# A change to a kernel

A Trainium2 kernel in raw Bass. Each change is traced through the code before it is run; then its result is given, and at the end why.

## The inputs

The reference program's inputs, by name, type and shape:

~~~text
x: float32 [3125, 64]
src: int32 [103125]
dst: int32 [103125]
edge_attr_16: float32 [103125, 16]
edge_attr_64: float32 [103125, 64]
edge_attr_9: float32 [103125, 9]
L0_gnn_W_in: float32 [64, 128]
L0_gnn_b_in: float32 [128]
L0_gnn_eW1: float32 [4, 256, 64]
L0_gnn_eb1: float32 [4, 64]
L0_gnn_eW2: float32 [4, 64, 64]
L0_gnn_eb2: float32 [4, 64]
L0_gnn_nW1: float32 [4, 192, 128]
L0_gnn_nb1: float32 [4, 128]
L0_gnn_nW2: float32 [4, 128, 128]
L0_gnn_nb2: float32 [4, 128]
L0_gnn_W_out: float32 [128, 64]
L0_gnn_b_out: float32 [64]
L1_gnn_Wq: float32 [64, 128]
L1_gnn_Cqk: float32 [64, 9, 128]
L1_gnn_Cv: float32 [64, 9, 128]
L1_gnn_k_w1: float32 [64, 64]
L1_gnn_k_b1: float32 [64]
L1_gnn_k_w2: float32 [64, 128]
L1_gnn_k_b2: float32 [128]
L1_gnn_v_w1: float32 [64, 64]
L1_gnn_v_b1: float32 [64]
L1_gnn_v_w2: float32 [64, 128]
L1_gnn_v_b2: float32 [128]
L1_gnn_W_out: float32 [128, 64]
L1_gnn_W_self: float32 [64, 64]
L1_gnn_gamma: float32 [64]
L1_gnn_beta: float32 [64]
L2_gnn_W1: float32 [144, 64]
L2_gnn_b1: float32 [64]
L2_gnn_W2: float32 [64, 64]
L2_gnn_b2: float32 [64]
L2_gnn_W3: float32 [128, 64]
L2_gnn_b3: float32 [64]
~~~

## The kernel

This version passes the check below. Parts that the changes do not touch are left out, as marked.

~~~python
from contextlib import ExitStack
import concourse.bass as bass
from concourse import mybir
ALU = mybir.AluOpType
ACT = mybir.ActivationFunctionType
AX = mybir.AxisListType
F32 = mybir.dt.float32
BF16 = mybir.dt.bfloat16
I32 = mybir.dt.int32
P = 128
N = 3125
NE = 103125
NB = -(-N // P)
NPAD = NB * P
W = 8
EC = -(-NE // P)
# ... lines 17 to 23 left out
GT = 4
GE = GT * P
PER = {"s": 1, "d": 1}
TILES = {o: groups(PER[o]) * PER[o] for o in "sd"}
G = TILES["d"] // GT
D = 64
HID = 128
LAYERS = 4
AHEAD = 4
CH = 5
CHN = CH * P
HALF = CHN // 2
NCH = NB // CH
BIG = 1.0e30
NOKEY = 255
A, S = 16, 9
H, HD = 8, 16
# ... lines 41 to 43 left out
FD = F_NODE + 1
WD = OKV + FD
CHUNK = -(-TILES["d"] // (2 * (LAYERS - 1) * GT)) * GT
# ... lines 47 to 50 left out
EC8 = -(-EC // W) * W
KQ = 16
# ... lines 53 to 58 stand in the diff
        self.n = 0
    def at(self, ins, by=1):
        self.n += by
        ins.then_inc(self.sem, by)
class Turn:
    def __init__(self, n, unroll, t, j, fixed):
        self.n, self.u, self.t, self.j, self.fixed = n, unroll, t, j, fixed
    def live(self, s):
        return not self.fixed or 0 <= self.t - s < self.n
    def has(self, s, lag):
        return not self.fixed or self.t - s - lag >= 0
    def i(self, s):
        return self.t - s if self.fixed else self.t * self.u + (self.j - s)
    def buf(self, s, n=2):
        return (self.j - s) % n
    def uses(self, s, n=2):
        return (self.t - s) // n + 1 if self.fixed else self.t * (self.u // n) + (self.j - s) // n + 1
def turns(eng, n, depth, lead, body, unroll=2):
# ... lines 77 to 89 left out
def build(nc, x_in, src_in, dst_in, ea16, ea64, ea9, L0_W_in, L0_b_in, L0_eW1, L0_eb1, L0_eW2, L0_eb2, L0_nW1,
# ... lines 91 to 93 left out
    with ExitStack() as ctx:
        signals = {}
        def sig(name):
            if name not in signals:
                signals[name] = Signal(nc, ctx, name)
            return signals[name]
        def sb(name, shape, dt=F32):
            return ctx.enter_context(nc.sbuf_tensor(name, shape, dt))
        def dram(name, shape, dt=F32):
            return nc.dram_tensor(name, shape, dt, kind="Internal").ap()
        PS = ctx.enter_context(nc.psum_tensor("psum", [P, 8 * 512], F32))
        bank = [PS[:, b * 512:(b + 1) * 512] for b in range(8)]
        pe, dve, act, pool, sp = nc.tensor, nc.vector, nc.scalar, nc.gpsimd, nc.sync
        done = sig("dve_step")
        loaded = sig("loaded")
        def join():
            nc.all_engine_barrier()
        def meet():
            nc.multi_engine_barrier([mybir.EngineType.PE, mybir.EngineType.DVE, mybir.EngineType.Activation, mybir.EngineType.SP])
        def step(ins):
            done.at(ins)
            dve.wait_ge(done.sem, done.n)
# ... lines 116 to 121 left out
        ident = sb("ident", [P, P])
        lane = sb("lane", [P, 1])
        node_iota = sb("node_iota", [P, P])
        ones = sb("ones", [P, P])
        before = sb("before", [P, P])
# ... lines 127 to 130 left out
        shT = dram("shT", [S, TILES["d"] * P])
        nodeT = dram("nodeT", [1 + TILES["d"] * P])
# ... lines 133 to 138 stand in the diff
            iota_done.at(pool.iota(lane[:], [[0, 1]], base=0, channel_multiplier=1, allow_small_or_imprecise_dtypes=True))
        def constants_dve():
# ... lines 141 to 151 left out
        def split_bias(row3, parts3, work):
            hi, mid, low, left = work
# ... lines 154 to 160 left out
        slots, keyrow, gidx, key, blk = {}, {}, {}, {}, {}
# ... lines 162 to 167 left out
        xn = sb("xn", [P, NB, D])
        xT = sb("xT", [D, NPAD])
        xc = sb("xc", [P, CH * D])
        xr = dram("xr", [NPAD, D])
        sq = sb("sq", [P, NB, D])
# ... lines 173 to 176 left out
        ptab = sb("ptab", [P, NB * D])
# ... lines 178 to 194 left out
        def tmp(name, shape, dt=F32):
            return pre.enter_context(nc.sbuf_tensor(name, shape, dt))
# ... lines 197 to 212 stand in the diff
        pattern = tmp("pattern", [P, WD])
        tile_ends = tmp("tile_ends", [1, NB], I32)
        table = tmp("table", [P, TILES["s"], 2])
# ... lines 216 to 218 left out
        cnt = tmp("cnt", [P, NB])
        first = tmp("first", [P, NB])
        itot = tmp("itot", [P, NB], I32)
        ngr = tmp("ngr", [P, NB])
        gend = tmp("gend", [P, NB])
        hit = tmp("hit", [P, 7, NB])
# ... lines 225 to 230 stand in the diff
        kvw2 = tmp("kvw2", [P, OKV])
        kvb2r = tmp("kvb2r", [3, OKV])
        kvb2 = tmp("kvb2", [3, OKV], BF16)
        kvb2w = split_work("kvb2w", OKV, tmp)
        hi8, lo8, node8, pos8 = bucket8, pos8, onesw8, rank8
# ... lines 236 to 238 left out
        def ts(name, shape, dt=F32):
            return sorting.enter_context(nc.sbuf_tensor(name, shape, dt))
# ... lines 241 to 451 left out
            def turn(k):
                if k.live(0):
                    if k.has(0, 2):
                        dve.wait_ge(counted.sem, counted.n + k.i(0) - 1)
                    digits_of(k, 0)
# ... lines 457 to 461 left out
            def turn(k):
                if k.live(0):
                    i, j = k.i(0), k.buf(0)
                    pe.wait_ge(digits.sem, digits.n + i + 1)
                    pe.nop(nofuse=True)
                    for t in range(W):
                        ins = pe.matmul(bank[3][:, 0:NB], oh_lo[j][:, t, :], oh_hi[j][:, t, :], start=False, stop=True, skip_group_check=True)
                    ins.then_inc(counted.sem, 1)
# ... lines 470 to 479 left out
            def turn(k):
                if k.live(0):
                    i, j = k.i(0), k.buf(0)
                    if k.has(0, 2):
                        sp.wait_ge(turned_lo.sem, turned_lo.n + i - 1)
                        sp.nop(nofuse=True)
                    sp.dma_start(lo_bc[j][:], lorow[bass.ds(i * (W * P), W * P)].partition_broadcast(P)).then_inc(lo_in[j].sem, 16)
                    if k.has(0, 2):
                        sp.wait_ge(tie_set.sem, tie_set.n + i - 1)
                        sp.nop(nofuse=True)
                    sp.dma_start(node_bc[j][:], noderow[bass.ds(i * (W * P), W * P)].partition_broadcast(P)).then_inc(node_in[j].sem, 16)
# ... lines 491 to 518 left out
            def turn(k):
                if k.live(1):
                    i, j = k.i(1), k.buf(1)
                    act.wait_ge(prefixed.sem, prefixed.n + i + 1)
                    if k.has(1, 2):
                        act.wait_ge(gathered.sem, gathered.n + i - 1)
                    act.copy(snap[j][:], bank[4][:, 0:(W + 1) * NB]).then_inc(snapped.sem, 1)
# ... lines 526 to 791 left out
        def features_sp(g):
# ... lines 793 to 797 left out
            for to, in_ in ((sh_in[j], ea9), (attr_in[j], ea16)):
                for p0, p1 in WHOLE:
                    feats_in[j].at(sp.dma_start(to[p0:p1, :, :].rearrange("p c f -> p (c f)"),
                                                in_[p0 * EC:p1 * EC, :].rearrange("(p c) f -> p c f", c=EC)[:, c0:c0 + FC, :].rearrange("p c f -> p (c f)")), 16)
                if tail > 0:
# ... lines 803 to 808 stand in the diff
            for j in range(2):
# ... lines 810 to 816 left out
        def keys_pe(o, at):
            pe.wait_ge(done.sem, at)
# ... lines 819 to 840 left out
        def factor_pe():
            pe.wait_ge(done.sem, biases_split)
            pe.wait_ge(weights_in.sem, weights_in.n)
# ... lines 844 to 849 stand in the diff
                    pe.wait_ge(e_relu.sem, e_relu.n + i + 1)
# ... lines 851 to 874 left out
        def factor_act():
# ... lines 876 to 878 left out
            def turn(k):
# ... lines 880 to 892 left out
                if k.live(5):
                    i, j = k.i(5), k.buf(5, AHEAD)
                    lo = 2 + 4 * k.buf(5)
# ... lines 896 to 929 left out
        keys_dve("s", keyt)
# ... lines 931 to 938 stand in the diff
            e_loaded[j].n += 16 * sum(loads[j::AHEAD])
# ... lines 940 to 945 left out
        def net_buffers(of):
            stack = ctx.enter_context(ExitStack())
            def nb(name, shape, dt=F32):
                return stack.enter_context(nc.sbuf_tensor(f"{name}_{of}", shape, dt))
# ... lines 950 to 952 left out
        net, gi, gx, msg, h1, pre_s, aggT, ohs = net_buffers("l0")
        chunks = ctx.enter_context(ExitStack())
        chunk = [chunks.enter_context(nc.sbuf_tensor(f"chunk{j}", [P, CHUNK, FD], F32)) for j in range(2)]
        turnedc = [chunks.enter_context(nc.sbuf_tensor(f"turnedc{j}", [GT * FD, CHUNK // GT * P], F32)) for j in range(2)]
        qst_b = chunks.enter_context(nc.sbuf_tensor("qst_b", [P, CH, D], F32))
        def edge_messages(o, local, feature=None, opening={}):
# ... lines 959 to 961 left out
            gi_set, oht_set, oh_set, local_done, pre_done, pre_turned, silu1, second, silu2, summed, added = (sig(x) for x in names)
            keys_in = [sig(f"keys_in{j}") for j in range(2)]
            rows_in = [sig(f"rows_in{j}") for j in range(AHEAD)]
# ... lines 965 to 984 left out
                def turn(k):
                    if k.live(0):
                        i, j = k.i(0), k.buf(0, AHEAD)
                        pool.wait_ge(gi_set.sem, gi_set.n + i + 1)
                        if k.has(0, AHEAD):
                            pool.wait_ge(pre_done.sem, pre_done.n + i - (AHEAD - 1))
                        pool.nop(nofuse=True)
                        for c_ in range(W):
                            pool.indirect_dma_start(gx[j][:, c_, :], None, xr, bass.IndirectOffsetOnAxis(ap=gi[j][:, c_:c_ + 1], axis=0)).then_inc(rows_in[j].sem, 16)
                turns(pool, n, depth, lead, turn, AHEAD)
            def messages_pe():
                def turn(k):
# ... lines 997 to 1023 left out
                    if k.live(4):
# ... lines 1025 to 1030 left out
                        for q in range(GT):
                            ins = pe.matmul(bank[2][:, q * P:(q + 1) * P], h1[:, q * P:(q + 1) * P], w2[:], start=False, stop=True,
                                            skip_group_check=True)
# ... lines 1034 to 1046 left out
            def messages_act():
                def turn(k):
# ... lines 1049 to 1056 left out
                    if feature and k.live(3):
# ... lines 1058 to 1061 left out
                        act.copy(feT[:], bank[4][0:4 * FD, 0:2 * P]).then_inc(fe_kept.sem, 1)
                    if k.live(4):
                        i, j = k.i(4), k.buf(4)
                        act.wait_ge(second.sem, second.n + i + 1)
                        if k.has(4, 2):
                            act.wait_ge(summed.sem, summed.n + i - 1)
                        act.activation(msg[j][:], bank[2][:, :], ACT.Silu).then_inc(silu2.sem, 1)
# ... lines 1069 to 1074 stand in the diff
                            dve.wait_ge(rows_in[j].sem, rows_in[j].n + (k.uses(0, AHEAD) - 1) * (16 * W))
                        dve.tensor_copy(gi[j][:], gidx[o][:, bass.ds(i * W, W)]).then_inc(gi_set.sem, 1)
                    if k.live(3):
                        i, j = k.i(3), k.buf(3)
                        dve.wait_ge(keys_in[j].sem, keys_in[j].n + k.uses(3) * 16)
                        if k.has(3, 1):
                            dve.wait_ge(local_done.sem, local_done.n + i)
                        dve.tensor_scalar(oht[:], kr[j][:], lane[:, 0:1], None, ALU.is_equal).then_inc(oht_set.sem, 1)
                    if k.live(5):
                        i, j = k.i(5), k.buf(5)
                        if k.has(5, 2):
                            dve.wait_ge(summed.sem, summed.n + i - 1)
# ... lines 1087 to 1111 left out
            part_added = sig("part_added")
# ... lines 1113 to 1137 left out
        def blocks_of(eng, o, i, tiles=W):
            ng = tiles // PER[o]
            return nc.values_load_multi_w_load_instructions(
                blk[o][0:1, bass.ds(i * ng, ng)], engines=[eng.engine], min_val=0, max_val=NB - 1,
                skip_runtime_bounds_check_because="each counts those of the NB - 1 inner block ends that lie at or before its group")[1]
# ... lines 1143 to 1344 left out
        def features_out_sp(l):
            sp.wait_ge(chunk_kept.sem, chunk_kept.n)
            sp.nop(nofuse=True)
            for h in range(2):
                t0, w = chunk_part(l, h)
                to = shT[:, t0 * P:(t0 + w) * P].rearrange("s (g t e) -> s t g e", t=GT, e=P)
                rows_out.at(sp.dma_start(slot_rows[:, t0 * FD:(t0 + w) * FD], chunk[h][:, 0:w, :].rearrange("p t r -> p (t r)")), 16)
                to_n = nodeT[1 + t0 * P:1 + (t0 + w) * P].rearrange("(a g t e) -> a t g e", a=1, t=GT, e=P)
                for t in range(GT):
                    features_out.at(sp.dma_start(to_n[:, t, :, :], turnedc[h][t * FD + F_NODE:t * FD + F_NODE + 1, 0:w // GT * P].rearrange("s (g e) -> s g e", e=P)), 16)
                    features_out.at(sp.dma_start(to[:, t, :, :], turnedc[h][t * FD + F_SH:t * FD + F_SH + S, 0:w // GT * P].rearrange("s (g e) -> s g e", e=P)), 16)
# ... lines 1356 to 1361 stand in the diff
            layer(l)
        chunks.close()
# ... lines 1364 to 1366 left out
        def t1(name, shape, dt=F32):
            return ctx1.enter_context(nc.sbuf_tensor(name, shape, dt))
# ... lines 1369 to 1399 left out
        def weights2_sp():
# ... lines 1401 to 1405 left out
            for k in range(2):
                loaded.at(sp.dma_start(w2[k * D:(k + 1) * D, k * D:(k + 1) * D], L2_W2), 16)
            loaded.at(sp.dma_start(b2r[:], L2_b2.partition_broadcast(3)), 16)
# ... lines 1409 to 1420 stand in the diff
        sp.wait_ge(loaded.sem, loaded.n)
        sp.wait_ge(features_out.sem, features_out.n)
        sp.wait_ge(rows_out.sem, rows_out.n)
        sp.nop(nofuse=True)
# ... lines 1425 to 1506 left out
        depth1, lead1 = 4, 7
# ... lines 1508 to 1510 left out
        def logits_sp():
            def turn(k):
                if k.live(0):
                    i, j = k.i(0), k.buf(0)
                    upto(sp, "oht1_set", k, 0, 2)
                    sp.nop(nofuse=True)
                    sp.dma_start(kr[j][:, 0:GE], keyrow["d"][bass.ds(i * GE, GE)].partition_broadcast(P)).then_inc(keys_in1[j].sem, 16)
                    upto(sp, "xa_set", k, 0, 2)
                    sp.nop(nofuse=True)
                    for s_ in range(S - 1):
                        sp.dma_start(shb[j][s_ % 2 * D:(s_ % 2 + 1) * D, s_ // 2, :],
                                     shT[s_:s_ + 1, bass.ds(i * GE, GE)].rearrange("a n -> (a n)").partition_broadcast(D)).then_inc(feat_in1[j].sem, 16)
            turns(sp, G, depth1, lead1, turn, AHEAD)
        def logits_pool():
            def turn(k):
                if k.live(0):
                    i, j, r = k.i(0), k.buf(0), k.buf(0, AHEAD)
                    upto(pool, "gi1_set", k, 0)
                    upto(pool, "turned1", k, 0, AHEAD)
                    upto(pool, "gx_read", k, 0, AHEAD)
# ... lines 1531 to 1537 stand in the diff
                    j, p = k.buf(3), t // 2
# ... lines 1539 to 1666 left out
        for j in range(2):
            keys_in1[j].n += 16 * (G // 2)
            wrows_in[j].n += 16 * (G // 2)
            feat_in1[j].n += 16 * (S - 1) * (G // 2)
# ... lines 1671 to 1677 stand in the diff
            return loop3.enter_context(nc.sbuf_tensor(name, shape, dt))
# ... lines 1679 to 1760 left out
        def exp_act():
            act.wait_ge(less_set.sem, less_set.n + MQ // 4)
            for c in range(4):
                part_ = attall[:, c * TILES["d"] * H // 4:(c + 1) * TILES["d"] * H // 4]
# ... lines 1765 to 1784 left out
        exp_act()
# ... lines 1786 to 1792 stand in the diff
        dve.memset(acc_odd[:], 0.0)
        loop2 = ExitStack()
        def t3(name, shape, dt=F32):
            return loop2.enter_context(nc.sbuf_tensor(name, shape, dt))
        v_in = [t3(f"v_in{j}", [P, W, H * HD]) for j in range(AHEAD)]
        msg1 = [t3(f"amsg{j}", [P, W, AW]) for j in range(2)]
# ... lines 1799 to 1805 stand in the diff
        acc_set = sig("part_added")
# ... lines 1807 to 1811 left out
        def sums_sp():
            def turn(k):
                if k.live(0):
                    i, r = k.i(0), k.buf(0, AHEAD)
                    upto(sp, "msg_set", k, 0, AHEAD)
                    sp.nop(nofuse=True)
                    sp.dma_start(v_in[r][:].rearrange("p t f -> p (t f)"), vtab[:, bass.ds(i * (W * H * HD), W * H * HD)]).then_inc(v_here[r].sem, 16)
            turns(sp, G2, depth2, lead2, turn, AHEAD)
        def sums_pe():
            def turn(k):
                if k.live(2):
                    i, j = k.i(2), k.buf(2)
                    upto(pe, "oh1_set", k, 2)
                    upto(pe, "msg_set", k, 2)
                    upto(pe, "exs", k, 2)
                    if k.has(2, 2):
                        pe.wait_ge(acc_set.sem, acc_set.n + (i - 1) * W)
                    pe.nop(nofuse=True)
                    for t in range(W):
                        ins = pe.matmul(psum_of(j, t), ohs2[j][:, t, :], msg1[j][:, t, :], start=True, stop=True)
                    ins.then_inc(s1["summed1"].sem, 1)
            turns(pe, G2, depth2, lead2, turn, AHEAD)
        def sums_act():
            def turn(k):
                if k.live(1):
                    i, j = k.i(1), k.buf(1)
                    upto(act, "summed1", k, 1, 2)
                    act.nop(nofuse=True)
                    act.copy(msg1[j][:, :, 0:H * (HD + 1)].rearrange("p t (h d) -> p t h d", h=H)[:, :, :, HD],
                             attall[:, bass.ds(i * (W * H), W * H)].rearrange("p (t h) -> p t h", h=H)).then_inc(s1["exs"].sem, 1)
# ... lines 1842 to 1872 left out
            s1[x].n += G2
# ... lines 1874 to 1880 stand in the diff
        upd, updT = hcur, z1T
# ... lines 1882 to 1919 left out
        def update1_act():
            for i in range(NCH):
# ... lines 1922 to 1924 left out
                act.copy(updT[:], PS[:, 0:CHN]).then_inc(evicted.sem, 1)
        update1_dve()
        update1_pe()
# ... lines 1928 to 1934 stand in the diff
        by_f = "p b f -> p f b"
        all_summed = sig("all_summed")
        step(dve.tensor_reduce(part[:], att_o[:].rearrange(by_f), AX.X, ALU.add))
        pe.wait_ge(done.sem, done.n)
# ... lines 1939 to 1945 left out
        pe.wait_ge(done.sem, done.n)
# ... lines 1947 to 1959 left out
        net, gi, gx, msg, h1, pre_s, aggT, ohs = net_buffers("l2")
        fe = [sb(f"fe{j}", [P, W * FD]) for j in range(2)]
        feT = sb("feT", [4 * FD, 2 * P])
# ... lines 1963 to 1974 stand in the diff
            sd_done.at(act.activation(dinv[:], dinv[:], ACT.Sqrt))
# ... lines 1976 to 1978 left out
        def gather_p_features(i):
            bl = blocks_of(pe, "d", i)
            for c_ in range(2):
                for half in range(2):
                    at = (2 * c_ + half) * P
                    pe.matmul(bank[0][:, at:at + P], feT[:, c_ * P:(c_ + 1) * P], w1e[half],
                              start=at == 0, stop=True, skip_group_check=True)
            for t in range(W):
# ... lines 1987 to 1993 stand in the diff
            def bias(i):
                dve.wait_ge(product.sem, product.n + i + 1)
                dve.tensor_tensor(qs[i % 2][:], bank[i % 2][:, 0:CH * D].rearrange("p (b f) -> p b f", f=D),
                                  b3[:].unsqueeze(1).broadcast_to([P, CH, D]), ALU.add).then_inc(biased.sem, 1)
# ... lines 1998 to 2021 left out
        update2_act()
# ... lines 2023 to 2106 stand in the diff
        result.at(sp.dma_start(out[(NB - 1) * P:N, :], xn[0:N - (NB - 1) * P, NB - 1, :]), 16)
        sp.wait_ge(result.sem, result.n)
        sp.nop(nofuse=True)
# ... lines 2110 to 2130 left out
~~~

## The check

Each version is built for the chip and then run in the instruction-level simulator with its race detector on. The run must end, and the outputs must be finite and agree with the reference within bounds. A version can fail by a data race, a semaphore race, a deadlock, NaN or inf, wrong values, a read of memory that it has not written, or a refusal by the build. The simulator fills memory that was never written with NaN and refuses most reads of bytes that still belong to an earlier tile.

## Change 1, to the kernel above

~~~diff
--- before.py
+++ after.py
@@ -53,6 +53,15 @@
 MQ = TILES["d"] // KQ
 LQ = MQ * P
 assert MQ * KQ == TILES["d"] and KQ * H == P
+TW = TILES["s"]
+PT = (NE + NB * NB * (P - 1)) // P
+PT = -(-PT // W) * W
+NG16 = TW // (2 * W)
+EMPTY = float(NOKEY * P + P - 1)
+COUNT_AT, RANK_AT = 46, 120
+LAG = 10
+SIDE = 2
+assert NG16 * 2 * W == TW
 class Signal:
     def __init__(self, nc, ctx, name):
         self.sem = ctx.enter_context(nc.semaphore("s_" + name))
@@ -133,6 +142,9 @@
         lorow = dram("lorow", [EC8 * P], BF16)
         noderow = dram("noderow", [EC8 * P])
         xr2 = dram("xr2", [NPAD, XW])
+        pair_slots = dram("pair_slots", [PT * P, 1])
+        pair_blk = dram("pair_blk", [PT])
+        pair_row = sb("pair_row", [P, TW], I32)
         iota_done = sig("iota")
         def constants_pool():
             iota_done.at(pool.iota(node_iota[:], [[1, P]], base=0, channel_multiplier=0, allow_small_or_imprecise_dtypes=True))
@@ -197,16 +209,18 @@
         NG = EC // FC
         src = tmp("src", [P, EC], I32)
         dst = tmp("dst", [P, EC], I32)
-        bucket8 = tmp("bucket", [P, EC8])
+        bucket8 = tmp("bucket", [P, TW])
         bucket = bucket8[:, 0:EC]
-        member = tmp("member", [P, EC])
-        onesw8 = tmp("onesw", [P, EC8])
+        member_w = tmp("member", [P, TW])
+        member = member_w[:, 0:EC]
+        onesw8 = tmp("onesw", [P, TW])
         onesw = onesw8[:, 0:EC]
-        rank8 = tmp("rank", [P, EC8])
+        rank8 = tmp("rank", [P, TW])
         rank = rank8[:, 0:EC]
-        pos8 = tmp("pos", [P, EC8])
+        pos8 = tmp("pos", [P, TW])
         pos = pos8[:, 0:EC]
-        ibuf = tmp("ibuf", [P, EC], I32)
+        ibuf_w = tmp("ibuf", [P, TW], I32)
+        ibuf = ibuf_w[:, 0:EC]
         row = {o: tmp(f"row_{o}", [P, EC], I32) for o in "sd"}
         rec_s = tmp("rec_s", [P, EC, 2])
         low_d = tmp("low_d", [P, EC], I32)
@@ -225,6 +239,8 @@
         gb = tmp("gb", [P, 7])
         gcol = tmp("gcol", [P, 7])
         keyt = tmp("keyt", [P, 8 * P], BF16)
+        before_b = tmp("before_b", [P, P], BF16)
+        ones_b = tmp("ones_b", [P, 1], BF16)
         EW = 4
         kvw1 = tmp("kvw1", [D, 2 * D])
         kvb1 = tmp("kvb1", [P, 1])
@@ -803,6 +819,173 @@
                     feats_in[j].at(sp.dma_start(
                         to[P - 1:P, 0:tail, :].rearrange("a c f -> a (c f)"),
                         in_[(P - 1) * EC + c0:(P - 1) * EC + c0 + tail, :].rearrange("(a c) f -> a (c f)", a=1)), 16)
+        hot_set, pair_step, diag_set, pair_picked = sig("hot_set"), sig("pair_step"), sig("diag_set"), sig("pair_picked")
+        pair_counted, pair_sums, pair_ranked, pair_out = sig("pair_counted"), sig("pair_sums"), sig("pair_ranked"), sig("pair_out")
+        hot_room = sq[:].rearrange("p b f -> p (b f)")
+        rec_flat, table_flat = rec_s[:].rearrange("p c r -> p (c r)"), table[:].rearrange("p t r -> p (t r)")
+        tile_no, upto_tile, prod = rec_flat[0:NB, 0:PT], table_flat[0:NB, 0:PT], table_flat[:, 0:2 * W * NB]
+        tile_blk, of_tile, sums_t = node8[0:NB, :], rank8[0:NB, :], member_w[0:NB, :]
+        pair_base = lo8[0:NB, :]
+        base_T, pair_ends = hit[0:NB, 0, :], hit[0:NB, 1, :]
+        spread_ps = PS[0:NB, 4 * 512:4 * 512 + TW]
+        def hot(u, n):
+            lo = u % (16 // n) * n * W * NB // 2
+            return hot_room[:, lo:lo + n * W * NB // 2].bitcast(BF16).rearrange("p (t b) -> p t b", b=NB)
+        def diag(u):
+            lo = u % 6 * 2 * W * NB
+            return rec_flat[0:NB, lo:lo + 2 * W * NB] if u % 6 < 4 else table_flat[0:NB, lo - 6 * W * NB:lo - 4 * W * NB]
+        def pairs_step(ins):
+            pair_step.at(ins)
+            dve.wait_ge(pair_step.sem, pair_step.n)
+        def pairs_dve(i):
+            if i == COUNT_AT - 1:
+                step(dve.tensor_scalar(ibuf_w[:], gidx["s"][:], 7, None, ALU.logical_shift_right))
+                dve.tensor_copy(before_b[:], before[:])
+                dve.memset(ones_b[:], 1.0)
+                dve.tensor_copy(rank8[0:1, :], blk["s"][0:1, 0:TW])
+                step(dve.tensor_scalar(member_w[:], key["s"][:], float(NOKEY), float(P), ALU.is_ge, ALU.mult))
+                step(dve.tensor_tensor(hi8[:], member_w[:], ibuf_w[:], ALU.add))
+            u = i - COUNT_AT
+            if 0 <= u < NG16 // 2:
+                if u >= 4:
+                    dve.wait_ge(pair_counted.sem, u - 3)
+                hot_set.at(dve.tensor_tensor(hot(u, 4), node_iota[:, 0:NB].unsqueeze(1).broadcast_to([P, 4 * W, NB]),
+                                             hi8[:, u * 4 * W:(u + 1) * 4 * W].unsqueeze(2).broadcast_to([P, 4 * W, NB]), ALU.is_equal))
+            if i == 76:
+                dve.wait_ge(pair_counted.sem, NG16 // 2)
+                pairs_step(dve.tensor_copy(sums_t, spread_ps))
+            if i == 82:
+                dve.wait_ge(pair_sums.sem, 1)
+                step(dve.tensor_copy(tile_blk, spread_ps))
+                dve.tensor_scalar(of_tile, tile_blk, lane[0:NB, 0:1], None, ALU.is_equal)
+                dve.memset(table_flat[0:NB, TW:TW + 1], 0.0)
+                step(dve.tensor_tensor(table_flat[0:NB, TW + 1:2 * TW], tile_blk[:, 1:TW], tile_blk[:, 0:TW - 1], ALU.is_equal))
+            if i == 83:
+                step(dve.tensor_tensor_scan(pair_base, table_flat[0:NB, TW:2 * TW], sums_t, 0.0, ALU.mult, ALU.add))
+                step(dve.tensor_tensor(pair_base, pair_base, sums_t, ALU.subtract))
+            if 84 <= i < 93:
+                for b in range((i - 84) * 3, min((i - 83) * 3, NB)):
+                    step(dve.scalar_tensor_tensor(table_flat[0:NB, 0:TW], tile_blk, float(b), sums_t, ALU.is_equal, ALU.mult,
+                                                  accum_out=cnt[0:NB, b:b + 1]))
+            if i == 93:
+                step(dve.tensor_scalar(itot[0:NB, :], cnt[0:NB, :], float(P - 1), None, ALU.add))
+                step(dve.tensor_scalar(itot[0:NB, :], itot[0:NB, :], 7, None, ALU.logical_shift_right))
+                step(dve.tensor_copy(ngr[0:NB, :], itot[0:NB, :]))
+                step(dve.tensor_tensor_scan(gend[0:NB, :], ones[0:NB, 0:NB], ngr[0:NB, :], 0.0, ALU.mult, ALU.add))
+                pairs_step(dve.tensor_tensor(first[0:NB, :], gend[0:NB, :], ngr[0:NB, :], ALU.subtract))
+            if i == 98:
+                step(dve.memset(upto_tile, 1.0))
+                step(dve.tensor_tensor_scan(tile_no, upto_tile, upto_tile, -1.0, ALU.mult, ALU.add))
+            if i == 99:
+                dve.wait_ge(pair_sums.sem, 2)
+                step(dve.tensor_copy(gb[0:NB, 0:1], bank[4][0:NB, 0:1]))
+                step(dve.tensor_scalar(first[0:NB, :], first[0:NB, :], gb[0:NB, 0:1], None, ALU.add))
+                step(dve.tensor_tensor(pair_ends, first[0:NB, :], ngr[0:NB, :], ALU.add))
+                pairs_step(dve.tensor_scalar(first[0:NB, :], first[0:NB, :], float(P), None, ALU.mult))
+            if i == 105:
+                dve.wait_ge(pair_sums.sem, 3)
+                pairs_step(dve.tensor_copy(base_T, bank[4][0:NB, 32:32 + NB]))
+            if i == 111:
+                dve.wait_ge(pair_sums.sem, 4)
+                pairs_step(dve.tensor_tensor(pair_base, pair_base, spread_ps, ALU.add))
+            if i == 100:
+                step(dve.tensor_scalar(upto_tile, tile_no, pair_ends[:, 0:1], None, ALU.is_ge))
+            if 100 <= i < 113:
+                for b in range(max(2 * (i - 100), 1), min(2 * (i - 99), NB)):
+                    step(dve.scalar_tensor_tensor(upto_tile, tile_no, pair_ends[:, b:b + 1], upto_tile, ALU.is_ge, ALU.add))
+            if i == 113:
+                step(dve.tensor_scalar(tile_no, upto_tile, float(NB), None, ALU.is_ge))
+                pairs_step(dve.scalar_tensor_tensor(upto_tile, tile_no, float(1024 - NB), upto_tile, ALU.mult, ALU.add))
+            if i == 119:
+                dve.wait_ge(pair_sums.sem, 5)
+                dve.tensor_scalar(member_w[0:1, 0:512], bank[4][0:1, :], float((NB - 1) * 1025), None, ALU.min)
+                pairs_step(dve.tensor_scalar(node8[0:1, 0:512], bank[5][0:1, :], float((NB - 1) * 1025), None, ALU.min))
+            if i == 124:
+                dve.wait_ge(pair_sums.sem, 6)
+                pairs_step(dve.tensor_scalar(rank8[0:1, 0:PT - 1024], bank[4][0:1, 0:PT - 1024], float((NB - 1) * 1025), None, ALU.min))
+            u = i - RANK_AT - 8
+            if 0 <= u < NG16:
+                dve.wait_ge(pair_ranked.sem, u + 1)
+                step(dve.tensor_tensor(prod.rearrange("p (t b) -> p t b", b=NB), bank[4 + u % 2][:, 0:2 * W * NB].rearrange("p (t b) -> p t b", b=NB),
+                                       hot(u, 2), ALU.mult))
+                pair_picked.at(dve.tensor_reduce(hi8[:, u * 2 * W:(u + 1) * 2 * W], prod.rearrange("p (t b) -> p t b", b=NB), AX.X, ALU.add))
+                dve.wait_ge(pair_picked.sem, pair_picked.n)
+            u = i - RANK_AT
+            if 0 <= u < NG16:
+                hot_set.at(dve.tensor_tensor(hot(u, 2), node_iota[:, 0:NB].unsqueeze(1).broadcast_to([P, 2 * W, NB]),
+                                             hi8[:, u * 2 * W:(u + 1) * 2 * W].unsqueeze(2).broadcast_to([P, 2 * W, NB]), ALU.is_equal))
+                if u >= 6:
+                    dve.wait_ge(pair_ranked.sem, u - 5)
+                diag_set.at(dve.tensor_tensor(diag(u).rearrange("p (t b) -> p t b", b=NB), ident[0:NB, 0:NB].unsqueeze(1).broadcast_to([NB, 2 * W, NB]),
+                                              pair_base[:, u * 2 * W:(u + 1) * 2 * W].unsqueeze(2).broadcast_to([NB, 2 * W, NB]), ALU.mult))
+            if i == RANK_AT + 8 + NG16:
+                step(dve.tensor_copy(ibuf_w[:], hi8[:]))
+                step(dve.tensor_scalar(pair_row[:], ibuf_w[:], P - 1, None, ALU.bitwise_and))
+                step(dve.tensor_scalar(ibuf_w[:], ibuf_w[:], 7, None, ALU.logical_shift_right))
+            if i == RANK_AT + 9 + NG16:
+                step(dve.scalar_tensor_tensor(lo8[:], pair_row[:], float(PT), ibuf_w[:], ALU.mult, ALU.add))
+                step(dve.tensor_scalar(hi8[:], key["s"][:], float(NOKEY), float(2 * PT * P), ALU.is_ge, ALU.mult))
+                step(dve.tensor_tensor(pair_row[:], lo8[:], hi8[:], ALU.add))
+                pairs_step(dve.memset(rec_flat[:, 0:PT], EMPTY))
+        def pairs_pe(t):
+            u = t - COUNT_AT - LAG
+            if 0 <= u < NG16 // 2:
+                pe.wait_ge(hot_set.sem, u + 1)
+                pe.nop(nofuse=True)
+                for k in range(4 * W):
+                    c = u * 4 * W + k
+                    ins = pe.matmul(spread_ps[:, c:c + 1], hot(u, 4)[:, k, :], ones_b[:], start=True, stop=True, skip_group_check=True)
+                pair_counted.at(ins)
+            if t == 76 + LAG:
+                pe.wait_ge(pair_step.sem, 1)
+                pe.nop(nofuse=True)
+                for lo, hi in ((0, 512), (512, TW)):
+                    ins = pe.matmul(spread_ps[:, lo:hi], ones[0:1, 0:NB], rank8[0:1, lo:hi], start=True, stop=True)
+                pair_sums.at(ins)
+            if t == 93 + LAG:
+                pe.wait_ge(pair_step.sem, 2)
+                pe.nop(nofuse=True)
+                pair_sums.at(pe.matmul(bank[4][0:NB, 0:1], before[0:NB, 0:NB], gend[0:NB, NB - 1:NB], start=True, stop=True))
+            if t == 99 + LAG:
+                pe.wait_ge(pair_step.sem, 3)
+                pe.nop(nofuse=True)
+                pair_sums.at(pe.transpose(bank[4][0:NB, 32:32 + NB], first[0:NB, :], ident[0:NB, 0:NB]))
+            if t == 105 + LAG:
+                pe.wait_ge(pair_step.sem, 4)
+                pe.nop(nofuse=True)
+                for lo, hi in ((0, 512), (512, TW)):
+                    ins = pe.matmul(spread_ps[:, lo:hi], base_T, of_tile[:, lo:hi], start=True, stop=True)
+                pair_sums.at(ins)
+            if t == 113 + LAG:
+                pe.wait_ge(pair_step.sem, 6)
+                pe.nop(nofuse=True)
+                for h in range(2):
+                    ins = pe.matmul(bank[4 + h][0:1, :], ones[0:NB, 0:1], upto_tile[:, h * 512:(h + 1) * 512], start=True, stop=True)
+                pair_sums.at(ins)
+            if t == 119 + LAG:
+                pe.wait_ge(pair_step.sem, 7)
+                pe.nop(nofuse=True)
+                pair_sums.at(pe.matmul(bank[4][0:1, 0:PT - 1024], ones[0:NB, 0:1], upto_tile[:, 1024:PT], start=True, stop=True))
+            u = t - RANK_AT - LAG
+            if 0 <= u < NG16:
+                pe.wait_ge(hot_set.sem, NG16 // 2 + u + 1)
+                pe.wait_ge(diag_set.sem, u + 1)
+                pe.wait_ge(pair_step.sem, 8)
+                if u >= 2:
+                    pe.wait_ge(pair_picked.sem, u - 1)
+                pe.nop(nofuse=True)
+                to = bank[4 + u % 2][:, 0:2 * W * NB]
+                pe.matmul(to, before_b[:], hot(u, 2).rearrange("p t b -> p (t b)"), start=True, stop=True, skip_group_check=True)
+                pair_ranked.at(pe.matmul(to, ones[0:NB, :], diag(u), start=False, stop=True, skip_group_check=True))
+        def pairs_sp():
+            sp.wait_ge(pair_step.sem, 8)
+            sp.nop(nofuse=True)
+            for lo, from_ in ((0, member_w), (512, node8), (1024, rank8)):
+                w = min(512, PT - lo)
+                pair_out.at(sp.dma_start(pair_blk[lo:lo + w].rearrange("(a n) -> a n", a=1), from_[0:1, 0:w]), 16)
+            sp.wait_ge(pair_step.sem, 9)
+            sp.nop(nofuse=True)
+            pair_out.at(sp.dma_start(pair_slots.rearrange("(p t) r -> p (t r)", p=P), rec_flat[:, 0:PT]), 16)
         whole, left = TILES["s"] // P, TILES["s"] % P
         table_in, keys_turned, keys_copied, keys_out = sig("table_in"), sig("keys_turned"), sig("keys_copied"), sig("keys_out")
         def table_s_sp():
@@ -844,6 +1027,7 @@
             def turn(k):
                 if k.t == keys_at:
                     keys_pe("s", table_kept)
+                pairs_pe(k.t)
                 if k.live(5):
                     i, j = k.i(5), k.buf(5)
                     lo = 2 + 4 * j
@@ -931,8 +1115,10 @@
         keys_sp("s", keyt)
         for g in range(8, NG):
             features_sp(g)
+        pairs_sp()
         for i in range(records_at, nf):
             records_dve(i)
+            pairs_dve(i)
         for x in namesf:
             sig(x).n += nf
         for j in range(AHEAD):
@@ -1069,6 +1255,8 @@
                 turns(act, n, depth, lead, turn, AHEAD)
             def messages_dve():
                 def turn(k):
+                    if k.fixed and k.t == 7 and "dve" in opening:
+                        opening["dve"]()
                     if k.live(0):
                         i, j = k.i(0), k.buf(0, AHEAD)
                         if k.has(0, AHEAD):
@@ -1356,6 +1544,7 @@
         def scatters_end():
             for j in range(AHEAD):
                 sp.wait_ge(e_gone[j].sem, e_gone[j].n)
+            sp.wait_ge(pair_out.sem, pair_out.n)
             sp.nop(nofuse=True)
         scatters_end()
         for l in range(LAYERS):
@@ -1409,12 +1598,25 @@
             loaded.at(sp.dma_start(w3a, L2_W3[0:D, :]), 16)
             loaded.at(sp.dma_start(w3b, L2_W3[D:2 * D, :]), 16)
             loaded.at(sp.dma_start(b3[:], rows(L2_b3)), 16)
+        pair_set, pair_gone = sig("pair_set"), [sig(f"pair_gone{j}") for j in range(2)]
+        def pair_values_dve():
+            step(dve.tensor_scalar(gidx["s"][:], gidx["s"][:], P - 1, None, ALU.bitwise_and))
+            pair_set.at(dve.scalar_tensor_tensor(key["s"][:], key["s"][:], float(P), gidx["s"][:], ALU.mult, ALU.add))
+        def pair_scatter_pool(c):
+            j = c % 2
+            if c >= 16:
+                pool.wait_ge(pair_gone[j].sem, 16 * (c // 2 - 7))
+                pool.nop(nofuse=True)
+            pair_gone[j].at(pool.indirect_dma_start(
+                pair_slots, bass.IndirectOffsetOnAxis(ap=pair_row[:, c:c + 1], axis=0), key["s"][:, c:c + 1], None,
+                bounds_check=PT * P - 1, oob_is_err=False), 16)
         weights1_act()
         weights1_sp()
         keyt_d = kr[0]
         keys_pe("d", done.n)
         layernorm(xn)
         x_rows_sp()
+        pair_values_dve()
         keys_dve("d", keyt_d)
         keys_sp("d", keyt_d)
         transpose_nodes(xn, xT)
@@ -1531,7 +1733,12 @@
                     pool.nop(nofuse=True)
                     for t in range(GT):
                         pool.indirect_dma_start(gx2[r][:, t, :], None, xr2, bass.IndirectOffsetOnAxis(ap=gi1[j][:, t:t + 1], axis=0)).then_inc(rows_in1[r].sem, 16)
-            turns(pool, G, depth1, lead1, turn, AHEAD)
+                    for c in range(SIDE * i, SIDE * (i + 1)):
+                        pair_scatter_pool(c)
+            pool.wait_ge(pair_set.sem, pair_set.n)
+            turns(pool, G, depth1, G + depth1, turn, AHEAD)
+            for c in range(SIDE * G, TW):
+                pair_scatter_pool(c)
         def logits_pe():
             def main_x(k, t):
                 if k.live(3):
@@ -1671,7 +1878,7 @@
             v_out[j].n += 16 * (G // 2)
             sp.wait_ge(v_out[j].sem, v_out[j].n)
             sp.nop(nofuse=True)
-        join()
+        meet()
         loop1.close()
         loop3 = ExitStack()
         def t4(name, shape, dt=F32):
@@ -1786,7 +1993,7 @@
         for x in (rows_turned1, rows_kept1, back_turned, less_set):
             x.n += MQ // 4
         ex_set.n += 4
-        join()
+        meet()
         loop3.close()
         acc, acc_odd = t1("acc", [P, NB * AW]), t1("acc_odd", [P, NB * AW])
         dve.memset(acc[:], 0.0)
@@ -1799,7 +2006,7 @@
         ohs2 = [oh, t3("oh_c", [P, W, P])]
         for j in range(2):
             dve.memset(msg1[j][:], 1.0)
-        join()
+        meet()
         G2 = TILES["d"] // W
         names2 = ["oh1_set", "msg_set", "exs", "summed1"]
         s1 = {x: sig(x) for x in names2}
@@ -1874,7 +2081,7 @@
         acc_set.n += G2 * W
         for j in range(AHEAD):
             v_here[j].n += 16 * len(range(j, G2, AHEAD))
-        join()
+        meet()
         loop2.close()
         att_o = t1("att_o", [P, NB, D])
         den = t1("den", [P, CH * H])
@@ -1928,7 +2135,7 @@
         update1_act()
         for x in (upd_set, turned, evicted, copied, product):
             x.n += NCH
-        join()
+        meet()
         part = t1("part", [P, D])
         mu = t1("mu", [P, D])
         across = [P, NB, D]
@@ -1963,12 +2170,22 @@
         qst_c = sb("qst_c", [P, CH, D])
         dinv = sb("dinv", [P, NB])
         some = sb("some", [P, NB])
-        conv = sb("conv", [P, NB * D])
+        pair_val = sb("pair_val", [P, PT])
+        pair_int = sb("pair_int", [P, PT], I32)
+        pair_from, pair_to = sb("pair_from", [P, PT]), sb("pair_to", [P, PT])
+        blk_val = sb("blk_val", [1, PT])
+        blk_int = sb("blk_int", [1, PT], I32)
+        blk_from, blk_to = sb("blk_from", [1, PT], I32), sb("blk_to", [1, PT], I32)
+        x_parts = sb("x_parts", [P, 3, NB * D], BF16)
+        from_hot = [sb(f"from_hot{j}", [P, W, P], BF16) for j in range(2)]
+        to_hot = [sb(f"to_hot{j}", [P, W, P], BF16) for j in range(2)]
+        links = [sb(f"links{j}", [P, W, P], BF16) for j in range(2)]
+        zero_b = sb("zero_b", [1, 512], BF16)
         step(dve.memset(aggT[:], 0.0))
         transpose_nodes(xn, xT)
         node_products(xT, w1n)
         def degrees():
-            dve.memset(conv[:], 0.0)
+            dve.memset(zero_b[:], 0.0)
             dve.tensor_scalar(some[:], deg[:], 0.0, None, ALU.is_gt)
             var_done.at(dve.tensor_scalar(dinv[:], deg[:], 1.0, None, ALU.max))
             act.wait_ge(var_done.sem, var_done.n)
@@ -1987,7 +2204,29 @@
                 ins = pe.matmul(bank[0][:, t * D:(t + 1) * D], oht[:, t * P:(t + 1) * P],
                                 ptab[:, bass.ds(bl[t // PER["d"]] * D, D)], start=False, stop=True, skip_group_check=True)
             return ins
-        edge_messages("d", gather_p_features, feature=True, opening={"chunk": degrees})
+        pair_in = sig("pair_in")
+        def pairs_in_sp():
+            for j in range(2):
+                sp.wait_ge(pair_gone[j].sem, pair_gone[j].n)
+            sp.nop(nofuse=True)
+            pair_in.at(sp.dma_start(pair_val[:], pair_slots.rearrange("(p t) r -> p (t r)", p=P)), 16)
+            pair_in.at(sp.dma_start(blk_val[:], pair_blk.rearrange("(a n) -> a n", a=1)), 16)
+        def pairs_split_dve():
+            dve.wait_ge(pair_in.sem, pair_in.n)
+            for val, whole_, high, low in ((pair_val, pair_int, pair_from, pair_to), (blk_val, blk_int, blk_from, blk_to)):
+                bits = 7 if val is pair_val else 10
+                step(dve.tensor_copy(whole_[:], val[:]))
+                if bits == 7:
+                    step(dve.tensor_scalar(pair_val[:].bitcast(I32), whole_[:], bits, None, ALU.logical_shift_right))
+                    step(dve.tensor_copy(high[:], pair_val[:].bitcast(I32)))
+                    step(dve.tensor_scalar(whole_[:], whole_[:], P - 1, None, ALU.bitwise_and))
+                    step(dve.tensor_copy(low[:], whole_[:]))
+                else:
+                    step(dve.tensor_scalar(high[:], whole_[:], 1023, None, ALU.bitwise_and))
+                    step(dve.tensor_scalar(low[:], whole_[:], bits, None, ALU.logical_shift_right))
+                    step(dve.tensor_scalar(high[:], high[:], D, None, ALU.mult))
+                    step(dve.tensor_scalar(low[:], low[:], D, None, ALU.mult))
+        edge_messages("d", gather_p_features, feature=True, opening={"chunk": degrees, "sp": pairs_in_sp, "dve": pairs_split_dve})
         biased, silu_done = sig("biased"), sig("silu_done")
         qs = [qst, qst_c]
         def update2_dve():
@@ -2023,84 +2262,87 @@
         for x in (product, biased, silu_done):
             x.n += NCH
         layernorm(xn)
-        cv3 = conv[:].rearrange("p (b f) -> p b f", f=D)
+        cv3 = PS[:, 0:NB * D].rearrange("p (b f) -> p b f", f=D)
         dinv_b = dinv[:].unsqueeze(2).broadcast_to([P, NB, D])
-        step(dve.tensor_tensor(sq[:], xn[:], dinv_b, ALU.mult))
-        sp.wait_ge(done.sem, done.n)
-        sp.nop(nofuse=True)
-        loaded.at(sp.dma_start(xr.rearrange("(b p) f -> p b f", p=P), sq[:]), 16)
-        sp.wait_ge(loaded.sem, loaded.n)
-        sp.nop(nofuse=True)
-        join()
-        n3 = TILES["d"] // W
-        names3 = ("gi_set", "oh_set", "summed", "added")
-        gi_set, oh_set, summed, added = (sig(x) for x in names3)
-        tile_added = sig("part_added")
-        rows_in3 = [sig(f"rows_in{j}") for j in range(AHEAD)]
-        def conv_pool():
-            def turn(k):
-                if k.live(0):
-                    i, j = k.i(0), k.buf(0, AHEAD)
-                    pool.wait_ge(gi_set.sem, gi_set.n + i + 1)
-                    if k.has(0, AHEAD):
-                        pool.wait_ge(summed.sem, summed.n + i - (AHEAD - 1))
-                    pool.nop(nofuse=True)
-                    for c_ in range(W):
-                        pool.indirect_dma_start(gx[j][:, c_, :], None, xr, bass.IndirectOffsetOnAxis(ap=gi[j][:, c_:c_ + 1], axis=0)).then_inc(rows_in3[j].sem, 16)
-            turns(pool, n3, 4, 6, turn, AHEAD)
-        def conv_pe():
-            def turn(k):
-                if k.live(3):
-                    i, j, b = k.i(3), k.buf(3, AHEAD), k.buf(3)
-                    pe.wait_ge(oh_set.sem, oh_set.n + i + 1)
-                    pe.wait_ge(rows_in3[j].sem, rows_in3[j].n + k.uses(3, AHEAD) * (16 * W))
-                    if k.has(3, 2):
-                        pe.wait_ge(added.sem, added.n + i - 1)
-                    pe.nop(nofuse=True)
-                    for t in range(W):
-                        ins = pe.matmul(bank[b][:, t * D:(t + 1) * D], ohs[b][:, t, :], gx[j][:, t, :], start=True, stop=True)
-                    ins.then_inc(summed.sem, 1)
-            turns(pe, n3, 4, 6, turn, AHEAD)
+        meet()
+        n3 = PT // W
+        names3 = ("from_set", "to_set", "linked", "link_kept", "applied")
+        from_set, to_set, linked, link_kept, applied = (sig(x) for x in names3)
+        parts_set = sig("parts_set")
+        depth3, lead3 = 3, 4
+        def conv_parts_dve():
+            flat = "p b f -> p (b f)"
+            left = ptab[:]
+            step(dve.tensor_tensor(sq[:], xn[:], dinv_b, ALU.mult))
+            step(dve.tensor_copy(x_parts[:, 0, :], sq[:].rearrange(flat)))
+            step(dve.tensor_tensor(left, sq[:].rearrange(flat), x_parts[:, 0, :], ALU.subtract))
+            step(dve.tensor_copy(x_parts[:, 1, :], left))
+            parts_set.at(dve.tensor_tensor(x_parts[:, 2, :], left, x_parts[:, 1, :], ALU.subtract))
         def conv_dve():
             def turn(k):
                 if k.live(0):
-                    i, j = k.i(0), k.buf(0, AHEAD)
-                    if k.has(0, AHEAD):
-                        dve.wait_ge(rows_in3[j].sem, rows_in3[j].n + (k.uses(0, AHEAD) - 1) * (16 * W))
-                    dve.tensor_copy(gi[j][:], gidx["d"][:, bass.ds(i * W, W)]).then_inc(gi_set.sem, 1)
+                    i, j = k.i(0), k.buf(0)
+                    if k.has(0, 2):
+                        dve.wait_ge(linked.sem, linked.n + i - 1)
+                    dve.tensor_tensor(
+                        from_hot[j][:], node_iota[:].unsqueeze(1).broadcast_to([P, W, P]),
+                        pair_from[:, bass.ds(i * W, W)].unsqueeze(2).broadcast_to([P, W, P]), ALU.is_equal).then_inc(from_set.sem, 1)
+                    dve.tensor_tensor(
+                        to_hot[j][:], node_iota[:].unsqueeze(1).broadcast_to([P, W, P]),
+                        pair_to[:, bass.ds(i * W, W)].unsqueeze(2).broadcast_to([P, W, P]), ALU.is_equal).then_inc(to_set.sem, 1)
+            turns(dve, n3, depth3, lead3, turn)
+        def conv_pe():
+            for b in range(4):
+                pe.matmul(bank[b][:, :], zero_b[0:1, 0:P], zero_b[:], start=True, stop=True, skip_group_check=True)
+            pe.wait_ge(parts_set.sem, parts_set.n)
+            def blocks(row_, i):
+                return nc.values_load_multi_w_load_instructions(
+                    row_[0:1, bass.ds(i * W, W)], engines=[pe.engine], min_val=0, max_val=(NB - 1) * D,
+                    skip_runtime_bounds_check_because="a tile's blocks are clamped to the last block")[1]
+            def turn(k):
+                if k.live(1):
+                    i, j = k.i(1), k.buf(1)
+                    pe.wait_ge(from_set.sem, from_set.n + i + 1)
+                    pe.wait_ge(to_set.sem, to_set.n + i + 1)
+                    if k.has(1, 2):
+                        pe.wait_ge(link_kept.sem, link_kept.n + i - 1)
+                    pe.nop(nofuse=True)
+                    for t in range(W):
+                        at = (4 + 2 * j) * 512 + t * P
+                        ins = pe.matmul(PS[:, at:at + P], from_hot[j][:, t, :], to_hot[j][:, t, :], start=True, stop=True)
+                    ins.then_inc(linked.sem, 1)
                 if k.live(3):
-                    i, b = k.i(3), k.buf(3)
-                    if k.has(3, 2):
-                        dve.wait_ge(summed.sem, summed.n + i - 1)
-                    dve.tensor_tensor(
-                        ohs[b][:], node_iota[:].unsqueeze(1).broadcast_to([P, W, P]),
-                        key["d"][:, bass.ds(i * W, W)].unsqueeze(2).broadcast_to([P, W, P]), ALU.is_equal).then_inc(oh_set.sem, 1)
-                if k.live(4):
-                    i, j = k.i(4), k.buf(4)
-                    dve.wait_ge(summed.sem, summed.n + i + 1)
-                    if k.has(4, 1):
-                        dve.wait_ge(added.sem, added.n + i)
-                    dve.nop(nofuse=True)
-                    for t, b in enumerate(blocks_of(dve, "d", i)):
-                        a = conv[:, bass.ds(b * D, D)]
-                        ins = dve.tensor_tensor(a, a, bank[j][:, t * D:(t + 1) * D], ALU.add)
-                        if t < W - 1:
-                            ins.then_inc(tile_added.sem, 1)
-                            dve.wait_ge(tile_added.sem, tile_added.n + i * (W - 1) + (t + 1))
-                            dve.nop(nofuse=True)
-                    ins.then_inc(added.sem, 1)
-            turns(dve, n3, 4, 6, turn, AHEAD)
-        conv_pool()
+                    i, j = k.i(3), k.buf(3)
+                    pe.wait_ge(link_kept.sem, link_kept.n + i + 1)
+                    pe.nop(nofuse=True)
+                    of, to = blocks(blk_from, i), blocks(blk_to, i)
+                    for t in range(W):
+                        for part_ in range(3):
+                            ins = pe.matmul(PS[:, bass.ds(to[t], D)], links[j][:, t, :], x_parts[:, part_, bass.ds(of[t], D)],
+                                            start=False, stop=True, skip_group_check=True)
+                    ins.then_inc(applied.sem, 1)
+            turns(pe, n3, depth3, lead3, turn)
+        def conv_act():
+            def turn(k):
+                if k.live(2):
+                    i, j = k.i(2), k.buf(2)
+                    act.wait_ge(linked.sem, linked.n + i + 1)
+                    if k.has(2, 2):
+                        act.wait_ge(applied.sem, applied.n + i - 1)
+                    at = (4 + 2 * j) * 512
+                    act.copy(links[j][:, 0:GT, :], PS[:, at:at + 512].rearrange("p (t e) -> p t e", e=P))
+                    act.copy(links[j][:, GT:W, :], PS[:, at + 512:at + 1024].rearrange("p (t e) -> p t e", e=P)).then_inc(link_kept.sem, 1)
+            turns(act, n3, depth3, lead3, turn)
+        conv_parts_dve()
+        conv_dve()
         conv_pe()
-        conv_dve()
+        conv_act()
         for x in names3:
             sig(x).n += n3
-        tile_added.n += n3 * (W - 1)
-        for j in range(AHEAD):
-            rows_in3[j].n += 16 * W * len(range(j, n3, AHEAD))
-        join()
-        step(dve.tensor_tensor(cv3, cv3, dinv_b, ALU.mult))
-        step(dve.tensor_tensor(xn[:], xn[:], cv3, ALU.add))
+        dve.wait_ge(applied.sem, applied.n)
+        cv_sb = sq[:]
+        step(dve.tensor_tensor(cv_sb, cv3, dinv_b, ALU.mult))
+        step(dve.tensor_tensor(xn[:], xn[:], cv_sb, ALU.add))
         layernorm(xn)
         result = sig("keys_out")
         result.at(sp.dma_start(out[0:(NB - 1) * P, :].rearrange("(b p) f -> p b f", p=P), xn[:, 0:NB - 1, :]), 16)
~~~

### Trace

1. Hunks in order.
   - Constants: TW, PT, NG16, COUNT_AT, RANK_AT, LAG, SIDE.
   - DRAM `pair_slots` and `pair_blk`, SBUF `pair_row`.
   - Sorting temporaries widened to TW; `before_b` and `ones_b` added.
   - `pairs_dve`, `pairs_pe`, `pairs_sp` use sq, rec_s, table and banks 4 and 5, with hooks in the factor phase.
   - A DVE opening at turn 7; `scatters_end` also waits `pair_out`.
   - Pool scatters with `pair_gone[0..1]`; the logits pool loop is fully unrolled.
   - Several `join()` become `meet()`.
   - l2 gets new buffers, loading and splitting.
   - The gather convolution becomes one-hot links accumulated in banks 0 to 3.

2. Sizes. NB=25. `MQ * KQ == TILES["d"]` and the 16-tile assert agree with 832 tiles, taken as TW, so NG16=52. PT=(103125+625·127)//128=1425, rounded to 1432, so n3=179. rec_flat has 1612 columns and table_flat 1664; both hold 1432. The packed hot room is 1600 words: four slots of 400 or eight of 200.

3. Do the counting slots collide? hot(4) reuses slot 0 after `pair_counted >= 1`, which is unit 0. Unit 25 waits 22, which is unit 21. At i=76, DVE waits 26 before any two-group hot is written. This closes.

4. Do `pair_step` numbers match the waits? Increments fall at i=76 (1), 93 (2), 99 (3), 105 (4), 111 (5), 113 (6), 119 (7), 124 (8) and the end (9). PE waits 1 at t=86, 2 at 103, 3 at 109, 4 at 115, 6 at 123, 7 at 129, and 8 from 130. Each PE write to bank 4 or 5 follows the DVE read of its earlier contents: for instance the write at t=123 follows step 6, after the spread read of step 5.

5. Could DVE and PE wait on each other? DVE at i=82 needs PE t=86, i=99 needs 103, i=124 needs 129, and rank pick i=128+u needs t=130+u. PE at t needs DVE i=t-10 for most of its waits, and at the latest i=t-4 in the ranking, where it waits `pair_picked`. Among the new waits there is no cycle. What the factor pipeline adds is on left-out lines.

6. Ranking buffers. diag slots 0 to 3 are rec_flat 0:1600; slots 4 and 5 are table 400:800 and 800:1200; prod is table 0:400. diag(4) is written at i=124, after `pair_sums >= 6`, so the last upto_tile read is over. diag(6) waits ranked 1, which is unit 0. hot(8) is written at i=128, after the pick of unit 0 in that same call. Bank reuse at u=2 waits `pair_picked >= 1`. The last unit, 51, waits picked 50, which is unit 49. This closes.

7. Values. sums_t is [gather block, tile]. The scan with the same-block flag gives running sums and the subtraction makes them exclusive. cnt[b',b] becomes tiles by (cnt+127)>>7. The row totals' exclusive prefix comes through `before`. base_T as stationary with of_tile gives first[b'][blk(tile)]. The tile code is 1024·b'+b; surplus tiles clamp to 24·1025, which splits to 24 and 24. Ranks stay exact in fp32, below 183296.

8. Slot address. pos&127 times PT plus pos>>7 matches the `(p t)` view. Empty slots gain 2·PT·P and fail the bound. EMPTY=32767 splits to 255 and 127, and 255 matches no lane, so an empty slot gives no link.

9. DRAM writers. SP writes all of `pair_slots` from the memset rec_flat after step 9. `pair_blk` comes from three rows of 512, 512 and 408. Later DVE writes avoid member_w, node8 and rank8, which those DMAs read. `pair_out` is awaited only in `scatters_end`, which is after the temporaries seem to close. Is rec_s memory reused first? The barrier and stack lines are left out, so this stays open.

10. Pool scatter. `pair_gone[j]` at c=16 waits 16 while c=0,2,…,14 have all been issued on the same semaphore. The Trainium skill says several DMAs sharing a semaphore can fill such a count before the first has landed. Does data depend on it? pair_row and key["s"] are not rewritten afterwards, and SP waits the full 6656 per semaphore before reading, so the partial wait only throttles. The wait can still be met by different increments. That is the weakest new line if same-queue increments are not taken as ordered.

11. Pool values. `pair_set` is awaited before the scatters; key["s"] then holds key·128+(gidx&127). SIDE·G=416 scatters sit in the loop and 416 follow.

12. `meet()` omits Pool. The gathers into gx2 have their counts awaited by their consumers, and gi1 is read only by those gathers. The pending scatters use buffers outside the closed stacks. The attention stages visible here use SP loads, so Pool may lag safely.

13. l2 loading. `opening["dve"]` fires at fixed turn 7 and needs a lead above 7; that lead and the "sp" hook are left out. Given both, SP waits for all scatters, loads both tensors, and DVE waits `pair_in`. Every split result goes through `step`. The block rows are int32, multiplied by 64 to at most 1536, so a 64-wide slice ends at 1600.

14. Convolution pipeline. DVE at i waits linked i-1, which is trip i-2 in the same buffer. PE waits link_kept i-1 before rewriting banks 4+2j and 5+2j. ACT waits applied i-1 before rewriting links[j]. For i=2 each needs 1, for i=90 each needs 89, for i=178 each needs 177. Totals are 179. ACT reads one bank pair while PE writes the other or banks 0 to 3.

15. Accumulators. Four K=1 matmuls with start=True write zero to banks 0 to 3 after `meet()`. The products use start=False, and the skill says they add where bits are set. Nothing later in that phase clears these banks, since the link matmuls start only in banks 4 to 7. A 64-column slice at a multiple of 64 never crosses a bank. DVE reads them only after the full `applied`.

16. Arithmetic. from_hot as stationary gives [from,to] counts up to 128, exact in bf16. links as stationary then yields [to,D]. Three bf16 parts carry about 24 bits, with fp32 accumulation. Blocks agree: &1023 is the key side (from), >>10 the gather side (to).

17. Space. l2 gains about 69 KB (eight 5728-byte rows, x_parts 9600, six 2048-byte one-hots, zero_b 1024) less 6400 for conv. Attention buffers are on stacks closed by then, so a fit is plausible; the total cannot be formed.

18. Weighing. The new counts, aliases and arithmetic close. The riskiest new access is the scatter throttle on shared semaphores; its data use is closed by SP's wait on `pair_gone[j].n`. Second is rec_s reuse before `pair_out`, resting on left-out lines. The forecast is a pass, with a semaphore race as the chief alternative.

Verdict before the run: it passes the check (chance of passing: 62 in 100).

### Result

The version failed with a semaphore race.

~~~text
SemaphoreRace: Pool (I-40444) waits for semaphore $198 s_pair_gone0 >= 3296, which can be met by Pool (I-40335) (incremented it to 3296) and also by Pool (I-40437) (incremented it to 3408): on hardware the wait may pass after either.
~~~

## Trying a fix

Step 10 found this throttle. At c=426, 16 * (c // 2 - 7) is 3296, reached by c=410 (I-40335); I-40437 is c=424, reaching 3408. Each wait must cover every increment already issued on its semaphore; alternating batches of eight achieve that without new semaphores.

~~~diff
--- before.py
+++ after.py
@@ -1604,7 +1604,7 @@
             pair_set.at(dve.scalar_tensor_tensor(key["s"][:], key["s"][:], float(P), gidx["s"][:], ALU.mult, ALU.add))
         def pair_scatter_pool(c):
-            j = c % 2
-            if c >= 16:
-                pool.wait_ge(pair_gone[j].sem, 16 * (c // 2 - 7))
+            j = c // 8 % 2
+            if c >= 16 and c % 8 == 0:
+                pool.wait_ge(pair_gone[j].sem, pair_gone[j].n)
                 pool.nop(nofuse=True)
             pair_gone[j].at(pool.indirect_dma_start(
~~~

At every eighth scatter Pool waits for all increments issued on that semaphore, so later ones follow the wait in Pool's order. At most sixteen scatters remain outstanding, and 832 divides into 104 batches, so each semaphore still ends at 6656 for `pairs_in_sp`. No memory or semaphore is added. The main risk is a second fault in the later l2 loading or link phase, which the stopped run may have hidden. Chance of passing: 77 in 100.

The patched version passed the check.

The pass confirms that waiting for all increments issued on a semaphore removes the race, and the check meets no later fault in l2; the patched version was not run on a chip. The patch cures the fault, giving up the sliding throttle: each batch starts with at most eight scatters outstanding. "Each wait must cover every increment" is too strong: an uncounted increment ordered after the counted ones is also safe. No other printed place needs mending.

## Why change 1 failed

For a wait for at least a count, an uncounted increment is safe when it is ordered after the wait, or after the increments that the wait counted. The message reports a wait with neither order, and the Trainium skill's DMA page gives the ground: two DMAs in flight on one semaphore can satisfy a partial count early. Before the change these lines held no scatters; inside the loop, the waits on gathers likely ordered the earlier ones.

On a chip the early pass appears harmless. `pair_row` and `key["s"]` are not rewritten while scatters run, and `pairs_in_sp` waits for the full 6656 on each semaphore before reading. The wait only throttles, and even when met loosely it leaves at most 7·16 increments missing. Chip: not run.

The trace in hindsight. Step 10 reached the fault, yet it weighed the wait by the question of data: "so the partial wait only throttles". It also left the fault conditional on whether same-queue increments are taken as ordered, although the rule it had just cited already says that a later DMA's completions can fill the count. The answer about data tells whether bytes are harmed, but the check fails a wait that unordered increments can meet in more than one way, whatever the wait protects. Step 18 repeated the mistake: its "The new counts, aliases and arithmetic close" is false of this count, and SP's later full wait, which does close the data use, does nothing for the Pool wait itself.

The printed code gave the warning in advance. `16 * (c // 2 - 7)` leaves seven later scatters on the same semaphore already issued. In the tail, `for c in range(SIDE * G, TW)`, scatters follow one another with no gather and no `gx_read` wait between them. Step 10 tested only c = 16, inside the loop, and never ran a tail trip.

Step 9 left a doubt about reuse of `rec_s` before `pair_out`. The patched version has those lines unchanged and passed.

To carry over. When a change throttles DMAs with a wait below the count already issued on their semaphore, check that the later DMAs' increments are ordered after the counted ones, also in the tail after the loop; that no data depends on the wait does not clear it of a semaphore race.
